# A change to a kernel

A Trainium2 kernel in Tile for eight cores. Each change is traced through the code before it is run; then its result is given, and at the end why.

## The inputs

From the reference program:

~~~python
kernel_name = 'mk_adj_preln_d1_adj_128_044989'
_drawn_inputs = setup_float32
def setup_float32(seed: int = 0):
    np.random.seed(seed)
    _w = jnp.asarray
    def _rec_inputs():
        import jax
        import jax.numpy as jnp
        _gk = jax.random.key(0)
        x = -0.003407 + 1.001 * jax.random.normal(jax.random.fold_in(_gk, 1), (3327, 128), jnp.float32)
        _a = jax.random.bernoulli(jax.random.fold_in(_gk, 2), 0.00240457, (3327, 3327))
        _a = jnp.logical_or(_a, jnp.swapaxes(_a, -1, -2))
        _a = jnp.logical_or(_a, jnp.eye(3327, dtype=bool))
        _af = _a.astype(jnp.float32)
        _af = _af * jax.random.uniform(jax.random.fold_in(_gk, 3), (3327, 3327), jnp.float32, 0.05, 5.06092)
        adj = _af
        return x, adj
    x, adj = _rec_inputs()
    def _L0_gnn_setup():
        import jax, jax.numpy as jnp
        import numpy as np
        N = 1024
        D = 128
        H = 8
        key = jax.random.key(0)
        ks = jax.random.split(key, 7)
        s = (D * H) ** (-0.5)
        return {'x': jax.random.normal(ks[0], (N, D), dtype=jnp.float32), 'spatial_encoding': jax.random.normal(ks[1], (N, N), dtype=jnp.float32), 'edge_encoding': jax.random.normal(ks[2], (N, N), dtype=jnp.float32), 'Wq': jax.random.normal(ks[3], (D * H, D), dtype=jnp.float32) * s, 'Wk': jax.random.normal(ks[4], (D * H, D), dtype=jnp.float32) * s, 'Wv': jax.random.normal(ks[5], (D * H, D), dtype=jnp.float32) * s, 'Wo': jax.random.normal(ks[6], (D, D * H), dtype=jnp.float32) * s}
    _L0_gnn_all = _L0_gnn_setup()
    _L0_gnn_in = {k: v for k, v in _L0_gnn_all.items() if k in ('Wq', 'Wk', 'Wv', 'Wo', )}
    del _L0_gnn_all
    return {
        "x": x,
        "adj": adj,
        "L0_gnn_Wq": _L0_gnn_in["Wq"],
        "L0_gnn_Wk": _L0_gnn_in["Wk"],
        "L0_gnn_Wv": _L0_gnn_in["Wv"],
        "L0_gnn_Wo": _L0_gnn_in["Wo"],
    }
def setup_float32(seed=0):
    import zlib
    import numpy as np
    out = dict(_drawn_inputs(seed))
    spreads = {}
    factors = {'L0_gnn_Wq': 8.0, 'L0_gnn_Wk': 8.0}
    for name, (base, spread) in spreads.items():
        noise = np.random.default_rng([zlib.crc32(name.encode()), seed]).standard_normal(out[name].shape)
        drawn = base * np.exp(spread * noise) if base else spread * noise
        out[name] = jnp.asarray(drawn.astype(out[name].dtype))
    for name, factor in factors.items():
        out[name] = (out[name] * factor).astype(out[name].dtype)
    return out
def setup_inputs():
    return {k: jnp.asarray(v).astype(jnp.bfloat16) for k, v in setup_float32(0).items()}
~~~

## The kernel

This version passes the check below. Lines that stand in the diff are not repeated here, as marked.

~~~python
import concourse.bass as bass
import concourse.tile as tile
from concourse import mybir
BF = mybir.dt.bfloat16
F32 = mybir.dt.float32
ACTF = mybir.ActivationFunctionType
ALU = mybir.AluOpType
AX = mybir.AxisListType
N = 3327
NP = 3328
D = 128
NB = 26
GN = 4
NQ = NP // GN
J = NQ // 104
CH = 416
# ... lines 17 to 26 stand in the diff
def kernel(tc, ins, outs):
    nc = tc.nc
    x, adj = ins["x"], ins["adj"]
    Wq, Wk, Wv, Wo = (ins["L0_gnn_W" + c] for c in "qkvo")
    out = outs[0]
    def geo(eng):
        pid = eng.partition_id()
        return pid // 4, pid % 4
# ... lines 35 to 199 stand in the diff
                nc.scalar.activation(E[:, 9 * g:9 * g + nb, j * 104:(j + 1) * 104],
# ... lines 201 to 219 stand in the diff
                for m0 in range(0, NB, 3):
                    nm = min(3, NB - m0)
                    for g0 in range(0, 4 * nm, 3):
                        groups.append((q, c, m0, nm, g0, min(3, 4 * nm - g0)))
        osbs = {}
        def finish_unit(q, c, avp):
            avs = wp.tile([128, CH], F32, name="avs")
            nc.vector.tensor_copy(avs[:], avp[:])
            yield "pe"
            pt = misc_tile([104, 4, 128], F32)
            for s in range(2):
                nc.tensor.transpose(pt[:, s, :], avs[:, s * 104:(s + 1) * 104], identf[:])
            yield "pe"
            for s in range(2, 4):
                nc.tensor.transpose(pt[:, s, :], avs[:, s * 104:(s + 1) * 104], identf[:])
            yield "dve"
            osb = osbs[q]
            pv = pt[:].rearrange("p s (a c) -> p s a c", a=4)
            rec = wp.tile([104, 4, 4, 1], F32, name="rec")
            nc.vector.reciprocal(rec[:], pv[:, :, :, 8:9])
            nc.vector.tensor_tensor(rec[:], rec[:],
                                    qmask[:, 4 * c:4 * c + 4].unsqueeze(2).unsqueeze(3).broadcast_to([104, 4, 4, 1]),
                                    ALU.mult)
            nc.vector.tensor_tensor(osb[:, :, 4 * c:4 * c + 4, :].rearrange("p a j c -> p j a c"),
                                    pv[:, :, :, 0:8], rec[:].broadcast_to([104, 4, 4, 8]), ALU.mult)
            if c == NCH - 1:
                nc.gpsimd.dma_start(heads_view(oflat, hg_g * 512 + 4 * q * HS + ng_g * (NQ * 8), NQ, 104),
# ... lines 247 to 253 stand in the diff
                pt = misc_tile([128, 1024], BF)
                for t in range(8):
                    nc.tensor.transpose(pt[:, t * 128:(t + 1) * 128], O[:, t * 128:(t + 1) * 128], identb[:])
                nc.vector.tensor_copy(OT[:], pt[:].rearrange("p (t r) -> p t r", t=8))
            else:
                nc.sync.dma_start_transpose(OT[:], src)
            yield "wait"
            yield "pe"
            py = misc_tile([128, 128], F32)
            for t in range(8):
                nc.tensor.matmul(py[:], OT[:, t, :], WTo[:, t, :], start=(t == 0), stop=(t == 7))
                if t == 3:
                    yield "pe"
# ... lines 267 to 280 stand in the diff
        lane = deque()
        lane2 = deque()
        state = {"cur": None, "need": None, "ready": 0, "cur2": None, "ready2": 0}
        def run_one(i, pe_ok):
            if state["cur"] is None:
# ... lines 286 to 300 stand in the diff
                    return
                state["cur2"] = lane2.popleft()
            if i < state["ready2"]:
                return
            try:
                next(state["cur2"])
# ... lines 307 to 387 stand in the diff
        with tc.collective(replica_groups=[list(range(8))], shared_outs=[every[:]], sems=1) as cc:
            (recv,) = cc.sems
            cc.remote_dma_broadcast_einops(every[:], ysend[:].rearrange("p k d -> p (k d)"),
                                           remote_sem=recv, repeat="R p f -> S p R f")
            cc.wait_inc(recv, 16, acquire=[every[:]])
        ev = every[:].rearrange("p r (k d) -> p r k d", d=128)
        fin = fp.tile([128, 2, RT, 128], BF, name="fin")
        edge = fp.tile([1, 4, 128], BF, name="edge")
        nc.sync.dma_start(edge[:], ev[127:128, 0:4, RT - 1, :])
        for hg in range(2):
            xr = xs if hg == 0 else fp.tile([128, RT, D], BF, name="xr1")
            r0 = 1663 * hg
            xr = fp.tile([128, RT, D], BF, name="xr%d" % hg)
            nc.sync.dma_start(xr[:], x[r0:r0 + RT * 128, :].rearrange("(t p) d -> p t d", p=128))
            acc = fp.tile([128, RT, 128], F32, name="acc%d" % hg)
            nc.vector.tensor_tensor(acc[:], xr[:], ev[:, 4 * hg, :, :], ALU.add)
            for r in range(1, 4):
                nc.vector.tensor_tensor(acc[:], acc[:], ev[:, 4 * hg + r, :, :], ALU.add)
            if hg == 1:
                for r in range(4):
                    nc.vector.tensor_tensor(acc[0:1, 0, :], acc[0:1, 0, :], edge[:, r, :], ALU.add)
            nc.vector.tensor_copy(fin[:, hg], acc[:])
        nc.sync.dma_start(out[0:1536, :].rearrange("(t p) d -> p t d", p=128), fin[:, 0, 0:12, :])
        nc.sync.dma_start(out[1536:1663, :], fin[0:127, 0, 12, :])
        nc.sync.dma_start(out[1663:3327, :].rearrange("(t p) d -> p t d", p=128), fin[:, 1])
~~~

## The check

Each version is built for the chip and then run in the instruction-level simulator with its race detector on. The run must end, and the outputs must be finite and agree with the reference within bounds. A version can fail by a data race, a semaphore race, a deadlock, NaN or inf, wrong values, a read of memory that it has not written, or a refusal by the build. The simulator fills memory that was never written with NaN and refuses most reads of bytes that still belong to an earlier tile. Tile gives a tile its slot at its first write; tiles of one tag take their slots in the order in which the code first writes them, while other ready work may be reordered; a deadlock over slots is found when the kernel is built.

## Change 1, to the kernel above

~~~diff
--- before.py
+++ after.py
@@ -17,10 +17,10 @@
 NCH = NQ // CH
 HL = 64
 NQUAD = HL // 4
-SEGS = [(0, 1), (0, 2), (1, 4), (3, 7), (6, 13)]
-SEG_OF = [0, 1, 2, 2] + [3] * 4 + [4] * 8
 RT = 13
 HS = N * 8
+TILE = 131072
+SEGS = [(4 * q * HS // TILE, min(RT, (4 * (q + 1) * HS + 519) // TILE + 1)) for q in range(NQUAD)]
 SCALE = 128.0 ** -0.5
 def input_shard_spec():
     return {}
@@ -35,165 +35,179 @@
     hg_s, ng_s = geo(nc.sync)
     hg_g, ng_g = geo(nc.gpsimd)
     from contextlib import ExitStack
+    PE, ACT, DVE = mybir.EngineType.PE, mybir.EngineType.Activation, mybir.EngineType.DVE
     with ExitStack() as st0:
         st = st0.enter_context(ExitStack())
         cp = st0.enter_context(tc.sbuf_pool(name="const", bufs=1))
         dp = st0.enter_context(tc.tile_pool(name="dram", bufs=1, space=bass.MemoryType.DRAM))
         ps = st.enter_context(tc.psum_pool(name="ps", bufs=1))
         wp = st.enter_context(tc.sbuf_pool(name="work", bufs=2))
-        adjp = st.enter_context(tc.sbuf_pool(name="adjp", bufs=2))
         ap_ = st.enter_context(tc.sbuf_pool(name="apool", bufs=3))
+        adjp = st.enter_context(tc.sbuf_pool(name="adjp", bufs=5))
+        st.enter_context(tc.manual_schedule(
+            engines={PE, ACT, DVE, mybir.EngineType.Pool, mybir.EngineType.SP}))
         def sc_tile(shape, dt):
             return ps.tile(shape, dt, tag="sc", bufs=2, name="sc")
         def misc_tile(shape, dt):
             return ps.tile(shape, dt, tag="misc", bufs=1, name="misc")
+        def a_tile():
+            return ap_.tile([128, 12, CH], BF, tag="A", name="A")
+        seg = [{c: dp.tile([(t1 - t0) * TILE + 40960], BF, name="seg%d%s" % (i, c)) for c in "qkv"}
+               for i, (t0, t1) in enumerate(SEGS)]
+        oflat = dp.tile([(RT + 1) * TILE], BF, name="oflat")
+        mtab = dp.tile([4, 104 * J], F32, name="mtab")
+        xs = cp.tile([128, RT, D], BF, name="xs")
+        xsrc = x[bass.ds(hg_s * 1663, RT * 128), :].rearrange("(t p) d -> p t d", p=128)
+        wts = {}
+        def load_w(c, w):
+            wn = wp.tile([128, 8, D], BF, name="wn", bufs=4)
+            nc.sync.dma_start(wn[:], w[:, :].rearrange("(t p) d -> p t d", p=128))
+            wts[c] = wn
+        def load_adj(j, an, pad=True):
+            r0 = ng_s * NQ + j
+            if j < J - 1:
+                nc.sync.dma_start(an[0:104, 0:N], adj[bass.ds(r0, 104, 8), :])
+            else:
+                nc.sync.dma_start(an[0:96, 0:N], adj[bass.ds(r0, 96, 8), :])
+                nc.sync.dma_start(an[96:103, 0:N], adj[bass.ds(r0 + 96 * 8, 7, 8), :])
+                nc.sync.dma_start(an[103:104, 0:N], adj[bass.ds((ng_s * 3327 + 2) // 4 + 831, 1), :])
+            if pad:
+                nc.gpsimd.memset(an[0:104, N:NP], -30000.0)
+            return an
+        def ad_tile(shape):
+            return adjp.tile(shape, BF, tag="ad", name="ad")
+        nc.sync.dma_start(xs[:, 0:2, :], xsrc[:, 0:2, :])
+        load_w("k", Wk)
+        load_w("q", Wq)
         identb = cp.tile([128, 128], BF, name="identb")
         identf = cp.tile([128, 128], F32, name="identf")
         nc.gpsimd.memset(identf[:], 0.0)
         nc.gpsimd.affine_select(out=identf[:], in_=identf[:], compare_op=ALU.not_equal, fill=1.0,
                                 base=0, pattern=[[-1, 128]], channel_multiplier=1)
-        nc.vector.tensor_copy(identb[:], identf[:])
         eps = cp.tile([128, 1], F32, name="eps")
         nc.vector.memset(eps[:], 1e-5)
-        zt = cp.tile([128, 1024], BF, name="zt")
-        nc.vector.memset(zt[:], 0.0)
-        seg = [{c: dp.tile([(t1 - t0 + 1) * 131072], BF, name="seg%d%s" % (i, c)) for c in "qkv"}
-               for i, (t0, t1) in enumerate(SEGS)]
-        oflat = dp.tile([(RT + 1) * 131072], BF, name="oflat")
-        mtab = dp.tile([4, 104 * J], F32, name="mtab")
-        xs = cp.tile([128, RT, D], BF, name="xs")
-        xsrc = x[bass.ds(hg_s * 1663, RT * 128), :].rearrange("(t p) d -> p t d", p=128)
-        nc.sync.dma_start(xs[:, 0:1, :], xsrc[:, 0:1, :])
-        wts = {}
-        for c, w in (("k", Wk), ("q", Wq), ("v", Wv)):
-            wn = wp.tile([128, 8, D], BF, name="wn", bufs=4)
-            nc.sync.dma_start(wn[:], w[:, :].rearrange("(t p) d -> p t d", p=128))
-            wts[c] = wn
-        nc.sync.dma_start(xs[:, 1:, :], xsrc[:, 1:, :])
-        wo_n = wp.tile([128, 8, 128], BF, name="wn", bufs=4)
-        nc.sync.dma_start(wo_n[:], Wo[:, :].rearrange("p (t k) -> p t k", t=8))
-        for c in "qkv":
-            for i, (t0, t1) in enumerate(SEGS):
-                nc.gpsimd.dma_start(seg[i][c][(t1 - t0) * 131072:].rearrange("(p f) -> p f", p=128), zt[:])
-        for t in range(RT + 1):
-            nc.gpsimd.dma_start(oflat[t * 131072:(t + 1) * 131072].rearrange("(p f) -> p f", p=128), zt[:])
-        mones = cp.tile([4, 104 * J], F32, name="mones")
-        nc.vector.memset(mones[:], 1.0)
-        mw = nc.gpsimd.dma_start(mtab[:, :], mones[:])
-        mzero = cp.tile([1, 1], F32, name="mzero")
-        nc.vector.memset(mzero[:], 0.0)
-        nc.gpsimd.dma_start(mtab[3:4, 104 * J - 1:104 * J], mzero[:])
-        qmask = cp.tile([104, J], F32, name="qmask")
-        nc.sync.dma_start(qmask[:], mtab[bass.ds(ng_s, 1), :].rearrange("o (p j) -> (o p) j", j=J))
+        nc.vector.tensor_copy(identb[:], identf[:])
+        an_pro = [a_tile()[:].rearrange("p a b -> p (a b)") for j in range(3)] + [ad_tile([112, NP])]
+        load_adj(0, an_pro[0])
+        Kp = cp.tile([128, NB, 4, 32], BF, name="Kp")
+        Qp = cp.tile([112, J, 4, 32], BF, name="Qp")
+        Vp = [cp.tile([128, NB, 4, 32], BF, name="Vp%d" % i) for i in range(2)]
+        nc.gpsimd.memset(Kp[:], 0.0)
+        nc.gpsimd.memset(Qp[:], 0.0)
+        nc.gpsimd.memset(Vp[0][:], 0.0)
+        nc.gpsimd.memset(Vp[0][:, :, :, 8:9], 1.0)
+        mv = cp.tile([128, RT, 2], F32, name="mv")
+        rstd = cp.tile([128, RT, 1], F32, name="rstd")
+        hT = cp.tile([128, RT * 128], BF, name="hT")
+        def ln_stat(t):
+            s6 = wp.tile([128, 6], F32, name="s6")
+            nc.vector.bn_stats(s6[:], xs[:, t, :])
+            nc.vector.bn_aggr(mv[:, t, :], s6[:])
+        def ln_rstd(t0, t1):
+            sd = wp.tile([128, RT, 1], F32, name="sd")
+            nc.scalar.activation(sd[:, t0:t1, :], mv[:, t0:t1, 1:2], ACTF.Ln, bias=eps[:])
+            nc.scalar.activation(rstd[:, t0:t1, :], sd[:, t0:t1, :], ACTF.Exp, scale=-0.5)
+        def ln_apply(t, h):
+            nc.vector.tensor_scalar(h, xs[:, t, :], mv[:, t, 0:1], rstd[:, t, :], ALU.subtract, ALU.mult)
         WT = {}
-        for c in ("k", "q", "v"):
+        def prep_w(c):
             pt = sc_tile([128, 1024], BF)
             for t in range(8):
                 nc.tensor.transpose(pt[:, t * 128:(t + 1) * 128], wts[c][:, t, :], identb[:])
             WT[c] = cp.tile([128, 1024], BF, name="WT" + c)
             nc.vector.tensor_copy(WT[c][:], pt[:])
-        def prep_wo():
-            pt = misc_tile([128, 1024], BF)
-            for t in range(8):
-                nc.tensor.transpose(pt[:, t * 128:(t + 1) * 128], wo_n[:, t, :], identb[:])
-            w = cp.tile([128, 8, 128], BF, name="WTo")
-            nc.vector.tensor_copy(w[:], pt[:].rearrange("p (t d) -> p t d", t=8))
-            return w
-        mv = cp.tile([128, RT, 2], F32, name="mv")
-        rstd = cp.tile([128, RT, 1], F32, name="rstd")
-        hT = cp.tile([128, RT * 128], BF, name="hT")
-        def ln_stats(t0, t1):
-            for t in range(t0, t1):
-                s6 = wp.tile([128, 6], F32, name="s6")
-                nc.vector.bn_stats(s6[:], xs[:, t, :])
-                nc.vector.bn_aggr(mv[:, t, :], s6[:])
-            sd = wp.tile([128, RT, 1], F32, name="sd")
-            nc.scalar.activation(sd[:, t0:t1, :], mv[:, t0:t1, 1:2], ACTF.Sqrt, bias=eps[:])
-            nc.vector.reciprocal(rstd[:, t0:t1, :], sd[:, t0:t1, :])
-        def ln_apply(t):
-            h = wp.tile([128, D], BF, name="h")
-            nc.vector.tensor_scalar(h[:], xs[:, t, :], mv[:, t, 0:1], rstd[:, t, :], ALU.subtract, ALU.mult)
-            return h
-        def store_rows(t, c, sb):
+        def store_rows(t, c, sb, which):
             for i, (t0, t1) in enumerate(SEGS):
-                if t0 <= t < t1:
-                    nc.sync.dma_start(seg[i][c][(t - t0) * 131072:(t - t0 + 1) * 131072]
+                if t0 <= t < t1 and i in which:
+                    nc.sync.dma_start(seg[i][c][(t - t0) * TILE:(t - t0 + 1) * TILE]
                                       .rearrange("(p f) -> p f", p=128), sb[:])
-        def project(t, c, pool_tile, copy):
-            sb = wp.tile([128, 1024], BF, name="pj", bufs=4)
+        qk2 = {c: cp.tile([128, 128, 1], F32, name="max2" + c) for c in "qk"}
+        for c in "qk":
+            nc.gpsimd.memset(qk2[c][:], 0.0)
+        def norms(c, sb):
+            n2 = wp.tile([128, 128, 1], F32, name="n2", bufs=4)
             for u in range(2):
-                pp = pool_tile([128, 512], F32)
+                sq = wp.tile([128, 64, 8], F32, name="sq", bufs=1)
+                v = sb[:, u * 512:(u + 1) * 512].rearrange("p (n c) -> p n c", c=8)
+                nc.gpsimd.tensor_tensor(sq[:], v, v, ALU.mult)
+                for w in (4, 2):
+                    nc.gpsimd.tensor_tensor(sq[:, :, 0:w], sq[:, :, 0:w], sq[:, :, w:2 * w], ALU.add)
+                nc.gpsimd.tensor_tensor(n2[:, u * 64:(u + 1) * 64, :], sq[:, :, 0:1], sq[:, :, 1:2], ALU.add)
+            return lambda: nc.vector.tensor_tensor(qk2[c][:], qk2[c][:], n2[:], ALU.max)
+        def project(t, c):
+            sb = wp.tile([128, 1024], BF, name="pj", bufs=3)
+            for u in range(2):
+                pp = misc_tile([128, 512], F32)
                 nc.tensor.matmul(pp[:], hT[:, t * 128:(t + 1) * 128], WT[c][:, u * 512:(u + 1) * 512],
                                  start=True, stop=True)
                 yield "dve"
-                copy(sb[:, u * 512:(u + 1) * 512], pp[:])
+                nc.vector.tensor_copy(sb[:, u * 512:(u + 1) * 512], pp[:])
                 if u == 0:
                     yield "pe"
-            store_rows(t, c, sb)
-        ln_stats(0, 1)
-        h0 = ln_apply(0)
-        pt0 = sc_tile([128, 128], BF)
-        nc.tensor.transpose(pt0[:], h0[:], identb[:])
-        nc.vector.tensor_scalar_max(hT[:, 0:128], pt0[:], 0.0)
-        for c in "kqv":
-            for _ in project(0, c, sc_tile, nc.any.tensor_copy):
-                pass
-        ln_stats(1, RT)
-        Kp = cp.tile([128, NB, 4, 32], BF, name="Kp")
-        Qp = cp.tile([112, J, 4, 32], BF, name="Qp")
-        Vp = [cp.tile([128, NB, 4, 32], BF, name="Vp%d" % i) for i in range(2)]
-        for tl in [Kp, Qp] + Vp:
-            nc.gpsimd.memset(tl[:], 0.0)
-        for tl in Vp:
-            nc.gpsimd.memset(tl[:, :, :, 8:9], 1.0)
+            store_rows(t, c, sb, range(NQUAD))
+            proj_done.add((t, c))
+            if c in "qk":
+                upd = norms(c, sb)
+                yield "wait"
+                upd()
+        proj_done = set((0, c) for c in "kqv")
+        def project0(c):
+            sb = wp.tile([128, 1024], BF, name="pj", bufs=3)
+            for u in range(2):
+                pp = sc_tile([128, 512], F32)
+                nc.tensor.matmul(pp[:], hT[:, 0:128], WT[c][:, u * 512:(u + 1) * 512], start=True, stop=True)
+                (nc.vector.tensor_copy if u == 0 else nc.scalar.copy)(sb[:, u * 512:(u + 1) * 512], pp[:])
+            store_rows(0, c, sb, [0])
+            return sb
         def heads_view(t, base, rows, parts):
             return (t[bass.ds(base, 4 * HS)].rearrange("(a r) -> a r", a=4)[:, 0:rows * 8]
                     .rearrange("a (p f) -> p a f", p=parts))
+        class Prep:
+            def __init__(self, q):
+                self.q = q
+                self.base = hg_s * 512 + (4 * q * HS - SEGS[q][0] * TILE)
+                self.KT = wp.tile([128, NB, 128], BF, name="KT")
+                self.QT = wp.tile([128, J, 112], BF, name="QT")
+                self.kn = wp.tile([128, 4, 208], BF, name="kn")
+                self.vn = wp.tile([128, 4, 208], BF, name="vn")
+                self.qn = wp.tile([104, 4, J * 8], BF, name="qn")
+                self.vp = Vp[q % 2]
+            def load_kv(self, c, dst):
+                for a in range(4):
+                    nc.sync.dma_start(dst[:, a, :], seg[self.q][c][bass.ds(self.base + a * HS, NP * 8)]
+                                      .rearrange("(p f) -> p f", p=128))
+            def load_k(self):
+                self.load_kv("k", self.kn)
+            def load_q(self):
+                nc.sync.dma_start(self.qn[:], heads_view(seg[self.q]["q"], self.base + ng_s * (NQ * 8), NQ, 104))
+            def load_v(self):
+                self.load_kv("v", self.vn)
+            def pads(self):
+                nc.gpsimd.tensor_copy(Kp[:, :, :, 0:8], self.kn[:].rearrange("p a (b c) -> p b a c", c=8))
+                nc.gpsimd.tensor_copy(Qp[0:104, :, :, 0:8], self.qn[:].rearrange("p a (b c) -> p b a c", c=8))
+            def transposes(self):
+                nc.sync.dma_start_transpose(self.KT[:], Kp[:].rearrange("p b a c -> p (b a c)"))
+                nc.sync.dma_start_transpose(self.QT[:], Qp[:].rearrange("p b a c -> p (b a c)"))
+            def pad_v(self):
+                nc.gpsimd.tensor_copy(self.vp[:, :, :, 0:8], self.vn[:].rearrange("p a (b c) -> p b a c", c=8))
         def quad_prep(q):
-            sgi = SEG_OF[q]
-            src = seg[sgi]
-            base_s = hg_s * 512 + (4 * q * HS - SEGS[sgi][0] * 131072)
-            KT = wp.tile([128, NB, 128], BF, name="KT")
-            QT = wp.tile([128, J, 112], BF, name="QT")
-            kn = wp.tile([128, 4, 208], BF, name="kn")
-            vn = wp.tile([128, 4, 208], BF, name="vn")
-            qn = wp.tile([104, 4, J * 8], BF, name="qn")
-            for a in range(4):
-                nc.sync.dma_start(kn[:, a, :], src["k"][bass.ds(base_s + a * HS, NP * 8)].rearrange("(p f) -> p f", p=128))
-            nc.sync.dma_start(qn[:], heads_view(src["q"], base_s + ng_s * (NQ * 8), NQ, 104))
-            for a in range(4):
-                nc.sync.dma_start(vn[:, a, :], src["v"][bass.ds(base_s + a * HS, NP * 8)].rearrange("(p f) -> p f", p=128))
-            vp = Vp[q % 2]
-            nc.gpsimd.tensor_copy(Kp[:, :, :, 0:8], kn[:].rearrange("p a (b c) -> p b a c", c=8))
-            nc.gpsimd.tensor_copy(Qp[0:104, :, :, 0:8], qn[:].rearrange("p a (b c) -> p b a c", c=8))
-            nc.sync.dma_start_transpose(KT[:], Kp[:].rearrange("p b a c -> p (b a c)"))
-            nc.sync.dma_start_transpose(QT[:], Qp[:].rearrange("p b a c -> p (b a c)"))
-            nc.gpsimd.tensor_copy(vp[:, :, :, 0:8], vn[:].rearrange("p a (b c) -> p b a c", c=8))
-            return KT, QT, vp
+            p = Prep(q)
+            p.load_k()
+            p.load_q()
+            p.load_v()
+            p.pads()
+            p.transposes()
+            p.pad_v()
+            return p.KT, p.QT, p.vp
         E = cp.tile([128, NB, NQ], BF, name="E")
-        def load_adj(j):
-            an = adjp.tile([104, NP], BF, name="an", bufs=2)
-            r0 = ng_s * NQ + j
-            if j < J - 1:
-                nc.sync.dma_start(an[:, 0:N], adj[bass.ds(r0, 104, 8), :])
-            else:
-                nc.sync.dma_start(an[0:96, 0:N], adj[bass.ds(r0, 96, 8), :])
-                nc.sync.dma_start(an[96:103, 0:N], adj[bass.ds(r0 + 96 * 8, 7, 8), :])
-                nc.sync.dma_start(an[103:104, 0:N], adj[bass.ds((ng_s * 3327 + 2) // 4 + 831, 1), :])
-            nc.gpsimd.memset(an[:, N:NP], -30000.0)
-            return an
-        prepped = quad_prep(0)
-        for j in range(4):
-            an = load_adj(j)
-            anp = adjp.tile([104, NB, 128], BF, name="anp", bufs=2)
-            src = an[:].rearrange("p (m b) -> p b m", b=NB)
-            if j % 2 == 0:
-                nc.vector.tensor_copy(anp[:], src)
-            else:
-                nc.scalar.copy(anp[:], src)
+        def early_perm(j):
+            anp = ad_tile([112, NB, 128])
+            nc.vector.tensor_copy(anp[0:104], an_pro[j][0:104, 0:NP].rearrange("p (m b) -> p b m", b=NB))
+            return anp
+        def early_E(j, anp):
             pt = sc_tile([128, 3, 1024], BF)
             for b in range(NB):
-                nc.tensor.transpose(pt[:, b // 9, (b % 9) * 104:(b % 9 + 1) * 104], anp[:, b, :],
+                nc.tensor.transpose(pt[:, b // 9, (b % 9) * 104:(b % 9 + 1) * 104], anp[0:104, b, :],
                                     identb[0:104, 0:104])
             for g in range(3):
                 nb = min(9, NB - 9 * g)
@@ -201,19 +215,91 @@
                                      pt[:, g, 0:nb * 104].rearrange("p (b q) -> p b q", b=nb),
                                      ACTF.Exp, scale=2.0)
         def late_E(j):
-            an = load_adj(j)
-            anp = adjp.tile([112, NB, 128], BF, name="anp", bufs=2)
+            an = load_adj(j, ad_tile([112, NP]))
+            anp = ad_tile([112, NB, 128])
             nc.gpsimd.memset(anp[96:112, :, :], 0.0)
-            nc.gpsimd.tensor_copy(anp[0:104], an[:].rearrange("p (m b) -> p b m", b=NB))
-            et = adjp.tile([128, NB, 112], BF, name="et", bufs=1)
+            nc.gpsimd.tensor_copy(anp[0:104], an[0:104].rearrange("p (m b) -> p b m", b=NB))
+            et = ad_tile([128, NB, 112])
             nc.sync.dma_start_transpose(et[:], anp[:].rearrange("p b m -> p (b m)"))
             for g in range(0, NB, 9):
                 yield "act"
                 nb = min(9, NB - g)
                 nc.scalar.activation(E[:, g:g + nb, j * 104:(j + 1) * 104], et[:, g:g + nb, 0:104],
                                      ACTF.Exp, scale=2.0)
+        h01 = wp.tile([128, 2, D], BF, name="h01", bufs=1)
+        ln_stat(0)
+        ln_stat(1)
+        ln_rstd(0, 2)
+        for t in range(2):
+            ln_apply(t, h01[:, t, :])
+        pt0 = sc_tile([128, 256], BF)
+        for t in range(2):
+            nc.tensor.transpose(pt0[:, t * 128:(t + 1) * 128], h01[:, t, :], identb[:])
+        nc.vector.tensor_scalar_max(hT[:, 0:256], pt0[:], 0.0)
+        prep_w("k")
+        sb0 = {"k": project0("k")}
+        prep_w("q")
+        sb0["q"] = project0("q")
+        load_w("v", Wv)
+        load_adj(1, an_pro[1])
+        p0 = Prep(0)
+        p0.load_k()
+        p0.load_q()
+        load_adj(2, an_pro[2])
+        anp0 = early_perm(0)
+        prep_w("v")
+        sb0["v"] = project0("v")
+        p0.pads()
+        p0.transposes()
+        early_E(0, anp0)
+        anp1 = early_perm(1)
+        early_E(1, anp1)
+        p0.load_v()
+        load_adj(3, an_pro[3])
+        p0.pad_v()
+        prepped = p0.KT, p0.QT, p0.vp
+        anp2 = early_perm(2)
+        early_E(2, anp2)
+        anp3 = early_perm(3)
+        early_E(3, anp3)
+        zt = cp.tile([128, 1024], BF, name="zt")
+        nc.vector.memset(zt[:], 0.0)
+        nc.gpsimd.memset(Vp[1][:], 0.0)
+        nc.gpsimd.memset(Vp[1][:, :, :, 8:9], 1.0)
+        for c in "kqv":
+            store_rows(0, c, sb0[c], range(1, NQUAD))
+        for c in "qkv":
+            n = (SEGS[-1][1] - SEGS[-1][0]) * TILE
+            nc.sync.dma_start(seg[-1][c][n:n + 1024].rearrange("(p f) -> p f", p=1), zt[0:1, :])
+        upd0 = [norms(c, sb0[c]) for c in "qk"]
+        nc.sync.dma_start(xs[:, 2:, :], xsrc[:, 2:, :])
+        wo_n = wp.tile([128, 8, 128], BF, name="wn", bufs=4)
+        nc.sync.dma_start(wo_n[:], Wo[:, :].rearrange("p (t k) -> p t k", t=8))
+        mones = wp.tile([4, 104 * J], F32, name="mones", bufs=1)
+        nc.gpsimd.memset(mones[:], 1.0)
+        mzero = cp.tile([1, 1], F32, name="mzero")
+        nc.gpsimd.memset(mzero[:], 0.0)
+        qmask = cp.tile([104, J], F32, name="qmask")
+        def setup_rest():
+            nc.gpsimd.dma_start(mtab[:, :], mones[:])
+            nc.gpsimd.dma_start(mtab[3:4, 104 * J - 1:104 * J], mzero[:])
+            nc.gpsimd.dma_start(qmask[:], mtab[bass.ds(ng_g, 1), :].rearrange("o (p j) -> (o p) j", j=J))
+            yield
+            for upd in upd0:
+                upd()
+            for t in range(RT + 1):
+                nc.gpsimd.dma_start(oflat[t * TILE:(t + 1) * TILE].rearrange("(p f) -> p f", p=128), zt[:])
+                if t % 4 == 3:
+                    yield
+        def prep_wo():
+            pt = misc_tile([128, 1024], BF)
+            for t in range(8):
+                nc.tensor.transpose(pt[:, t * 128:(t + 1) * 128], wo_n[:, t, :], identb[:])
+                if t % 4 == 3:
+                    yield "pe" if t == 3 else "dve"
+            nc.vector.tensor_copy(WTo[:], pt[:].rearrange("p (t d) -> p t d", t=8))
+        WTo = cp.tile([128, 8, 128], BF, name="WTo")
         ysend = cp.tile([128, RT, 128], BF, name="ysend")
-        WTo = prep_wo()
         groups = []
         for q in range(NQUAD):
             for c in range(NCH):
@@ -247,7 +333,7 @@
                                     osb[:].rearrange("p a j c -> p a (j c)"))
         def proj_out(k, last=False):
             OT = wp.tile([128, 8, 128], BF, name="OT")
-            src = oflat[k * 131072:(k + 1) * 131072].rearrange("(p f) -> p f", p=128)
+            src = oflat[k * TILE:(k + 1) * TILE].rearrange("(p f) -> p f", p=128)
             if last:
                 O = wp.tile([128, 1024], BF, name="O", bufs=1)
                 nc.sync.dma_start(O[:], src)
@@ -267,14 +353,19 @@
             yield "dve"
             nc.vector.tensor_copy(ysend[:, k, :], py[:])
         def hT_rest():
-            hall = wp.tile([128, RT - 1, D], BF, name="hall", bufs=1)
-            for t in range(1, RT):
-                nc.vector.tensor_scalar(hall[:, t - 1, :], xs[:, t, :], mv[:, t, 0:1], rstd[:, t, :],
-                                        ALU.subtract, ALU.mult)
+            for t in range(2, RT):
+                ln_stat(t)
+                if t % 2:
+                    yield "dve"
+            ln_rstd(2, RT)
+            yield "wait"
+            hall = wp.tile([128, RT - 2, D], BF, name="hall", bufs=1)
+            for t in range(2, RT):
+                ln_apply(t, hall[:, t - 2, :])
                 if t % 3 == 0:
                     yield "dve"
             nc.vector.tensor_scalar_max(hall[:], hall[:], 0.0)
-            nc.sync.dma_start_transpose(hT[:, 128:].rearrange("d (t r) -> d t r", r=128),
+            nc.sync.dma_start_transpose(hT[:, 256:].rearrange("d (t r) -> d t r", r=128),
                                         hall[:].rearrange("p t d -> p (t d)"))
             yield "wait"
         from collections import deque
@@ -286,15 +377,20 @@
                 if not lane:
                     return
                 state["cur"] = lane.popleft()
-                state["need"] = "start"
-                state["ready"] = i
+                state["need"] = "pe"
+                state["ready"] = max(i, state["ready"])
             if i < state["ready"] or (state["need"] == "pe" and not pe_ok):
                 return
             try:
+                prev = state["need"]
                 state["need"] = next(state["cur"])
-                state["ready"] = i + (8 if state["need"] == "wait" else 1)
+                if prev == "pe" and state["need"] == "dve":
+                    state["need"] = next(state["cur"])
+                    prev = "dve"
+                state["ready"] = i + (8 if state["need"] == "wait" else 3 if state["need"] == "pe" and prev == "dve" else 1)
             except StopIteration:
                 state["cur"] = None
+                state["ready"] = i + 3
         def run_two(i):
             if state["cur2"] is None:
                 if not lane2:
@@ -307,81 +403,84 @@
                 state["ready2"] = i + 3
             except StopIteration:
                 state["cur2"] = None
-        def drain_lane():
-            while state["cur"] is not None or lane:
+        def drain_lane(upto=None):
+            while (state["cur"] is not None or lane) and (upto is None or not upto <= proj_done):
                 state["ready"] = 0
                 run_one(1 << 30, True)
-        tile_plan = {0: [1], 1: [2, 3], 2: [4, 5], 3: [6], 4: [7, 8], 5: [9, 10], 6: [11, 12]}
-        pend_av, pend_fin = deque(), deque()
+        pend_mul, pend_av = deque(), deque()
         done_k = 0
         A = avp = None
         ops = {0: prepped}
-        muls = {}
         LAG = 3
         def emit_av(q, c, m, Atile, ml, av_t):
             vp = ops[q][2]
             for a in range(4):
                 nc.tensor.matmul(av_t[32 * a:32 * a + 32, :], vp[:, m, a, :], Atile[:, 4 * ml + a, :],
                                  start=(m == 0), stop=(m == NB - 1), tile_position=(0, 32 * a))
-        with tc.manual_schedule(engines={mybir.EngineType.PE, mybir.EngineType.Activation, mybir.EngineType.DVE}):
-            for i, (q, c, m0, nm, g0, gn) in enumerate(groups):
-                if m0 == 0 and g0 == 0:
-                    avp = ps.tile([128, CH], F32, tag="av", bufs=1, name="avp")
-                    if c == 0:
-                        osbs[q] = wp.tile([104, 4, J, 8], BF, name="osb")
-                        if q == 0:
-                            lane.append(hT_rest())
-                            for j in range(4, J):
-                                lane2.append(late_E(j))
-                        for t in tile_plan.get(q, []):
-                            for cc in "kqv":
-                                lane.append(project(t, cc, misc_tile, nc.vector.tensor_copy))
-                        while done_k < RT - 1 and 16384 * (done_k + 1) <= 4 * N * (q - 1):
-                            lane.append(proj_out(done_k))
-                            done_k += 1
-                    elif q + 1 < NQUAD:
-                        drain_lane()
-                        ops[q + 1] = quad_prep(q + 1)
-                if g0 == 0:
-                    A = ap_.tile([128, 12, CH], BF, name="A")
-                KT, QT, _ = ops[q]
-                cs = c * CH
-                sc = sc_tile([128, 3, 512], F32)
-                for s in range(gn):
-                    m, a = m0 + (g0 + s) // 4, (g0 + s) % 4
-                    nc.tensor.matmul(sc[:, s, 0:CH], KT[32 * a:32 * a + 32, m, :],
-                                     QT[32 * a:32 * a + 32, 4 * c:4 * c + 4, 0:104], start=True, stop=True)
-                nc.scalar.activation(A[:, g0:g0 + gn, :], sc[:, 0:gn, 0:CH], ACTF.Exp, scale=SCALE)
-                run_two(i)
-                had_av = False
-                while pend_av and pend_av[0][0] <= i - LAG:
-                    _, args = pend_av.popleft()
-                    emit_av(*args)
-                    had_av = True
-                    if args[2] == NB - 1:
-                        pend_fin.append(finish_unit(args[0], args[1], args[5]))
-                if pend_fin:
-                    f = pend_fin.popleft()
+        def emit_mul(i, args):
+            q, c, m, Atile, ml, _ = args
+            Am = Atile[:, 4 * ml:4 * ml + 4, :]
+            nc.vector.tensor_tensor(Am, Am, E[:, m:m + 1, c * CH:c * CH + CH].broadcast_to([128, 4, CH]), ALU.mult)
+            pend_av.append((i, args))
+        for i, (q, c, m0, nm, g0, gn) in enumerate(groups):
+            if m0 == 0 and g0 == 0:
+                avp = ps.tile([128, CH], F32, tag="av", bufs=1, name="avp")
+                if c == 0:
+                    osbs[q] = wp.tile([104, 4, J, 8], BF, name="osb")
+                    if q + 1 < RT:
+                        for cc in "kqv":
+                            lane.append(project(q + 1, cc))
+                    if q == 0:
+                        lane.append(hT_rest())
+                        lane.append(prep_wo())
+                        for j in range(4, J):
+                            lane2.append(late_E(j))
+                        lane2.append(setup_rest())
+                    while done_k < RT - 1 and 16384 * (done_k + 1) <= 4 * N * (q - 1):
+                        lane.append(proj_out(done_k))
+                        done_k += 1
+                elif q + 1 < NQUAD:
+                    drain_lane({(t, cc) for t in range(*SEGS[q + 1]) for cc in "kqv"})
+                    ops[q + 1] = quad_prep(q + 1)
+            if g0 == 0:
+                A = a_tile()
+            KT, QT, _ = ops[q]
+            sc = sc_tile([128, 3, 512], F32)
+            for s in range(gn):
+                m, a = m0 + (g0 + s) // 4, (g0 + s) % 4
+                nc.tensor.matmul(sc[:, s, 0:CH], KT[32 * a:32 * a + 32, m, :],
+                                 QT[32 * a:32 * a + 32, 4 * c:4 * c + 4, 0:104], start=True, stop=True)
+            nc.scalar.activation(A[:, g0:g0 + gn, :], sc[:, 0:gn, 0:CH], ACTF.Exp, scale=SCALE)
+            run_two(i)
+            had_av = False
+            while pend_av and pend_av[0][0] <= i - LAG:
+                _, args = pend_av.popleft()
+                emit_av(*args)
+                had_av = True
+                if args[2] == NB - 1:
+                    f = finish_unit(args[0], args[1], args[5])
                     next(f)
                     lane.appendleft(f)
-                run_one(i, not had_av)
-                for ml in range(nm):
-                    if g0 <= 4 * ml + 3 < g0 + gn:
-                        m = m0 + ml
-                        Am = A[:, 4 * ml:4 * ml + 4, :]
-                        nc.vector.tensor_tensor(Am, Am, E[:, m:m + 1, cs:cs + CH].broadcast_to([128, 4, CH]),
-                                                ALU.mult)
-                        pend_av.append((i, (q, c, m, A, ml, avp)))
-            while pend_av:
-                _, args = pend_av.popleft()
-                emit_av(*args)
-            drain_lane()
-            for _ in finish_unit(NQUAD - 1, NCH - 1, avp):
+                    if state["cur"] is None:
+                        state["ready"] = i + 3
+            run_one(i, not had_av)
+            while pend_mul:
+                emit_mul(i - 1, pend_mul.popleft())
+            for ml in range(nm):
+                if g0 <= 4 * ml + 3 < g0 + gn:
+                    pend_mul.append((q, c, m0 + ml, A, ml, avp))
+        while pend_mul:
+            emit_mul(i, pend_mul.popleft())
+        while pend_av:
+            _, args = pend_av.popleft()
+            emit_av(*args)
+        drain_lane()
+        for _ in finish_unit(NQUAD - 1, NCH - 1, avp):
+            pass
+        while done_k < RT:
+            for _ in proj_out(done_k, True):
                 pass
-            while done_k < RT:
-                for _ in proj_out(done_k, True):
-                    pass
-                done_k += 1
+            done_k += 1
         st.close()
         fp = st0.enter_context(tc.sbuf_pool(name="fin", bufs=1))
         every = fp.tile([128, 8, RT * 128], BF, name="every")
~~~

### Trace

1. The diff, hunk by hunk.
- Constants: `SEGS` becomes one DRAM segment per quad (NQUAD = 16), each padded by 40960 elements. `SEG_OF` is gone.
- Pools: `adjp` gets one tag "ad" with 5 slots, and "A" gets `a_tile`. `manual_schedule` now covers all five engines and everything up to `st.close()`.
- Prologue: reordered. `an_pro` borrows the three A slots, `project0`/`Prep` are added, rstd is made through Ln/Exp, and there are new GpSimd `norms` into `qk2` through "n2".
- `late_E` moves to "ad". `setup_rest` and `prep_wo` become lane generators.
- `hT_rest` takes over the statistics for t >= 2.
- `run_one`: a popped generator now gets `state["ready"] = max(i, state["ready"])`, and a finished one leaves `state["ready"] = i + 3`.
- `drain_lane(upto)` may stop early. The main loop uses `pend_mul`, pushes finish units with `lane.appendleft(f)`, and resets `ready` only when `cur` is None.

2. Segments. HS = 26616 and 4*HS = 106464. q=0: (0, 1). q=1: end 213447//131072+1 = 2, so (0, 2). q=2: (1, 3). q=15: start 12, end min(13, 14) = 13, offset 1596960-1572864 = 24096. Its k read ends at 24096+512+3*26616+26624 = 131080, past the 131072 projected elements by 8. The 1024 zeros stored to `seg[-1][c][n:n + 1024]` cover them. The slice top 24096+512+19968+106464 = 151040 is below 172032.

3. Slots of "ad" and "A". First writes of "ad" run anp0, anp1, an_pro[3] (its load follows `early_E(1, anp1)`), anp2, anp3: five slots. The sixth, from `late_E(4)`, waits for anp0, whose readers come earlier in program order. "A" holds an_pro[0..2]; the first loop tile waits for `early_perm(0)`, also earlier. A view holds 12*416 = 4992 columns against 3328. No cycle appears. "pj" has 3 slots, and all three sb0 tiles are consumed before the loop. PSUM: sc 2*3 banks, misc 1, av 1, total 8.

4. Are E columns 416..831 written before unit c=1 uses them? A unit has 8*4+3 = 35 groups, so c=1 starts at i=35. `run_two` advances every 3 iterations: `late_E(4)` at 0,3,6,9; (5) at 10..19; (6) at 20..29; (7) at 30,33,36,39. The m=0 multiply of c=1 is emitted at i=37 and needs j=7, g=0, emitted at 33. m=9 comes after 47, with its chunk at 36. In order, with little slack. `setup_rest` writes `qmask` at i=40, and its second call at 43 emits `upd0`, which frees "n2" before `project(2)` needs a fifth tile.

5. The lane for the first trips. It holds project(1,k), (1,q), (1,v), `hT_rest`, `prep_wo`. AV matmuls occupy i ≡ 0,1,2 mod 4 from i=4, so "pe" steps run at i ≡ 3.
- k: i=0 (matmul and copy, need "pe", ready 3); i=3, "wait", ready 11; i=11 stops, ready 14.
- q: 14 is blocked; 15, ready 18; 19, "wait", ready 27; 27 stops, ready 30.
- v: 31, ready 34; 34 has an AV, so its second half would run at 35.

At i=35, c=1 begins, and `drain_lane({(t, cc) for t in range(*SEGS[q + 1]) ...})` runs before `run_one(i, ...)`. (1,v) is not in `proj_done`, so the drain has work to do.

6. What does that drain leave in `state`? It calls `run_one(1 << 30, True)`. v's matmul yields "dve"; the second `next` copies, stores, adds (1,v) and raises StopIteration. The handler sets `state["cur"] = None` and `state["ready"] = i + 3` with i = 2^30. The condition `not upto <= proj_done` is now false, so the loop ends and `ready` stays 2^30+3. Before the change a pop would have put `ready` back to i. Now `max(i, state["ready"])` keeps it huge.

7. Does anything clear it? At i=35 `run_one` pops `hT_rest` into `cur`, keeps ready = 2^30+3 and returns. At i=37 the last AV of (0,0) is emitted (stamp 34), and `next(f)` copies avp to avs. Then `lane.appendleft(f)` runs, but `if state["cur"] is None` is false because `hT_rest` sits there. No reset, so the lane is frozen. At i=72 the finish of (0,1) comes the same way, again with `appendleft`. The lane now reads: f(0,1), f(0,0), `prep_wo`, project(2,k), (2,q), (2,v), with `hT_rest` current. "avs" has two slots and both are held, which still fits.

8. The next drain is at i=105 (q=1, c=1), wanting t=1,2. `state["ready"] = 0` in its loop lets generators run: `hT_rest` finishes, then f(0,1) is popped before f(0,0). f(0,1) has c = 1 = NCH-1. It writes `osb[:, :, 4 * c:4 * c + 4, :]`, which is j = 4..7, and then issues `nc.gpsimd.dma_start(heads_view(oflat, ...), ... osb[:]...)` over all eight j. Who wrote j = 0..3 of `osbs[0]`? Only f(0,0) does, and it comes next in the lane, after the DMA in program order. `osb` for q=0 is the first tile of its tag and nothing clears it. The DMA therefore reads half a tile never written, on every schedule, because Tile takes dependencies from program order. f(0,0) then writes the half too late.

9. Consequence. The simulator holds NaN in those bytes. The store to `oflat` reads them. After this drain the lane is empty, so at i=107 f(1,0) finds `cur` None and sets ready = 110; the later order may recover, but quad 0 is already stored.

10. Remaining places. `norms` runs on GpSimd with SBUF operands only, and `qk2` feeds nothing printed. misc has one slot, but only one lane generator holds a misc tile at a time. `hT_rest` runs before project(2), so hT from column 256 on is ready. The SBUF total is not formed here; "ad" grows from 32448 to 33280 bytes, which is small.

11. Weighing. The prologue, slots, E order and segments close. The scheduling state does not: the leftover 2^30 in `ready` freezes the lane and `appendleft` reverses the two finish units of quad 0. The forecast is that the store of osb for quad 0 reads columns no instruction has yet written. The fault met first is that read.

Verdict before the run: it reads memory that it has not written, or goes out of bounds (chance of passing: 6 in 100).

### Result

The version deadlocked.

~~~text
concourse.bass_interp.DeadlockException: Deadlock detected!
Tile avs_3822 (needed by I-3823, InstTensorCopy from kernel.py::313) is waiting for a slot of tag 'avs' (without tag= or offset=, a tile's tag is its name) of pool 'work' (bufs=2); all of that tag's slots are held by avs_3170, avs_3487.
If the tiles on a line above must be live at the same time, raise bufs= for their tag or give some of them another tag.
Core 0, ins I-3824, InstTensorTensor from kernel.py::423 deadlocked waiting for instruction I-3823, InstTensorCopy from kernel.py::313 to start in instruction I-3824
Core 0, ins I-3830, InstTensorTensor from kernel.py::423 deadlocked waiting for instruction I-3824, InstTensorTensor from kernel.py::423 to start in instruction I-3830
Core 0, ins I-3837, InstMatmult from kernel.py::418 deadlocked waiting for instruction I-3824, InstTensorTensor from kernel.py::423 to complete in instruction I-3837
Core 0, ins I-3838, InstMatmult from kernel.py::418 deadlocked waiting for instruction I-3824, InstTensorTensor from kernel.py::423 to complete in instruction I-3838
Core 0, ins I-3838, InstMatmult from kernel.py::418 deadlocked waiting for instruction I-3837, InstMatmult from kernel.py::418 to start in instruction I-3838
Core 0, ins I-3839, InstMatmult from kernel.py::418 deadlocked waiting for instruction I-3837, InstMatmult from kernel.py::418 to start in instruction I-3839
Core 0, ins I-3840, InstMatmult from kernel.py::418 deadlocked waiting for ins
~~~

## Trying a fix

Step 6 found it: a drain leaves `ready` at 2^30+3. Here that recurs at i=245, where `proj_out(0)` remains queued; i=315 needs only t=4 and drains nothing. Thus avs_3170 (3,0) and avs_3487 (3,1) likely block avs_3822 (4,0) at I-3823. Clearing `ready` after each drained step suffices.

~~~diff
--- before.py
+++ after.py
@@ -408,4 +408,5 @@
                 state["ready"] = 0
                 run_one(1 << 30, True)
+                state["ready"] = 0
         pend_mul, pend_av = deque(), deque()
         done_k = 0
~~~

With `ready` cleared, `hT_rest` runs at i=35 to 59 and f(0,0) ends at 66, before f(0,1) is pushed at 72, so `osb` is whole when stored. Later, no generator holds the lane for 35 trips, so finish units keep their order and two "avs" slots suffice. The build stopped early, so a race or a value error may still show; passing is likelier than not. Chance of passing: 72 in 100.

The patched version passed the check.

The run confirms that clearing `ready` removes the slot deadlock, and shows no second fault for the checked inputs; it was not run on a chip. It does not test the trip numbers of the forecast. The patch cures the fault. It gives up the three-trip gap after a drain, as the next generator may start at once. `lane.appendleft(f)` still reverses two finish units if both wait; a first-in, first-out queue for the finish units alone, served ahead of the lane, would mend that.

## Why change 1 failed

The rule that decides the case: a stored readiness is kept across a pop by `max(i, state["ready"])`, so it must be a trip that the loop can reach. A drain's sentinel is not one. The reset under `if state["cur"] is None` comes too late once a generator has been popped. Before the change, each pop set `state["ready"] = i`, and the drain emptied the whole lane, so nothing queued could inherit the value.

The slots run out because the transposes that read "avs" last, and so release it, stand behind the frozen generator and come later in program order, and the manual order keeps them there.

On a chip. The build stops while the instructions are being ordered, so no program exists and nothing reaches a chip.

The trace in hindsight. Steps 6 and 7 found the stale `ready` and the freeze correctly, but the trace stopped using them too early. Step 7 closed "avs" with "both are held, which still fits", and step 9 with "the later order may recover", without following a later quad. Step 9 does hold for q=1, where the lane is empty after the drain. It fails from q=3, because `proj_out` is appended behind the projections and outlives the drain. Working out `SEGS` for q=3 to 5 would have shown three finish units with no drain between them that runs anything.

Step 11 says that the slots close, which those of "avs" do not, and makes the unwritten read the first fault, while the build finds the slot deadlock first. The reversed finish units of step 8 follow from the printed code, but no run reached them. In the patched version the first finish unit of quad 0 is served before the second is pushed, by a count over the printed lines, so their order there rests on timing and not on the queue.

To carry over. When a drain passes a sentinel time to a scheduler that stores readiness from it, and the drain may stop early, follow the stored value to the next pop. Then count the held slots through the first later trip on which the drain's condition is already met.
